# A change to a kernel

A Trainium2 kernel in raw Bass. Each change is traced through the code before it is run; then its result is given, and at the end why.

## The inputs

From the reference program:

~~~python
kernel_name = 'mk_decoder_preln_d1_seqx_r4_f0cea7'
~~~

The reference program's inputs, by name, type and shape:

~~~text
x: float32 [4, 1024, 256]
ctx_768: float32 [4, 77, 192]
L0_attn_W_in: float32 [1088, 256]
L0_attn_dw_weight: float32 [512, 4]
L0_attn_dw_bias: float32 [512]
L0_attn_W_bc: float32 [4096, 512]
L0_attn_W_out: float32 [256, 512]
L0_attn_skip: float32 [512]
L0_attn_A_log: float32 [32, 32]
L0_attn_dt_bias: float32 [32]
L0_xattn_wq: float32 [256, 256]
L0_xattn_bq: float32 [256]
L0_xattn_wk: float32 [192, 256]
L0_xattn_bk: float32 [256]
L0_xattn_wv: float32 [192, 256]
L0_xattn_bv: float32 [256]
L0_xattn_wo: float32 [256, 256]
L0_xattn_bo: float32 [256]
L0_ffn_sW1: float32 [1, 256, 1024]
L0_ffn_sb1: float32 [1, 1024]
L0_ffn_sW2: float32 [1, 1024, 256]
L0_ffn_sb2: float32 [1, 256]
L0_ffn_rW1: float32 [15, 256, 512]
L0_ffn_rb1: float32 [15, 512]
L0_ffn_rW2: float32 [15, 512, 256]
L0_ffn_rb2: float32 [15, 256]
L0_ffn_gW: float32 [256, 15]
L0_ffn_gb: float32 [15]
~~~

## The kernel

This version passes the check below. Parts that the changes do not touch are left out, as marked.

~~~python
from contextlib import ExitStack
import numpy as np
import concourse.bass as bass
# ... lines 4 to 9 stand in the diff
P = 128
B, T, DM = 4, 1024, 256
NTOK = B * T
DI, H, N, DH = 512, 32, 32, 16
KCONV = 4
L = 64
CH = 4
UT = CH * L
NU = NTOK // UT
TT = UT // P
NT = NTOK // P
UPB = T // UT
G, J = 8, 4
# ... lines 23 to 25 left out
class Signal:
    def __init__(self, sem, per):
        self.sem, self.per = sem, per
    def wait(self, eng, u, k):
        eng.wait_ge(self.sem, k if u is None else u * self.per + k)
def constants():
    c = {}
    c["ident"] = np.eye(P, dtype=np.float32)
    jn = np.arange(P) // N
    c["sel4"] = (jn[:, None] == np.arange(J)[None]).astype(np.float32)
    c["blockd"] = (jn[:, None] == (np.arange(J * DH) // DH)[None]).astype(np.float32)
    h = np.arange(64) % H
    c["selh"] = (h[:, None, None] == (np.arange(G)[:, None] * J + jn[None])[None]).astype(np.float32)
    c["causal"] = (np.arange(L)[None] >= (np.arange(P) % L)[:, None]).astype(np.float32)
    r = np.ones((P, 2 * CH * L), np.float32)
    r[:, ::L] = 0
    c["resetm"] = r
    c["contm"] = np.tile((np.arange(NU) % UPB != 0).astype(np.float32)[None], (P, 1))
# ... lines 44 to 49 stand in the diff
PA = PT // P
PBANKS = 5
SV, SW = 16.0, 64.0
PRING = [("xT", 0), ("xT", 1)] + [("val", m) for m in range(4)] + [("par",)]
PRING += [("gate", a) for a in range(PA)] + [("vt", a) for a in range(PA)]
PIDX = {k: i for i, k in enumerate(PRING)}
assert len(PRING) % PBANKS == 0
def projections(nc, d, x, st):
    with ExitStack() as ctx:
        def sb(name, shape, dt=F32):
            return ctx.enter_context(nc.sbuf_tensor("p_" + name, shape, dt))
        def ps(name, shape):
            return ctx.enter_context(nc.psum_tensor("pp_" + name, shape, F32))
        def sem(name):
            return ctx.enter_context(nc.semaphore("p_" + name))
        ident = sb("ident", [P, P])
# ... lines 66 to 71 left out
        mv = sb("mv", [P, NT, 2])
        std = sb("std", [P, NT])
        rstd = sb("rstd", [P, NT])
        xn = sb("xn", [P, 2, PA, DM])
        xnt = sb("xnt", [P, 2, PT])
# ... lines 77 to 86 left out
        w_loaded = sem("w_loaded")
        NW = 4
# ... lines 89 to 93 left out
        xn_ready = Signal(sem("xn_ready"), 1)
# ... lines 95 to 104 left out
        stored = [Signal(sem(f"stored{i}"), 16 * 4) for i in range(2)]
        w_in = sem("w_in")
# ... lines 107 to 120 left out
        block = ctx.enter_context(nc.Block())
        @block.sync
        def _(sp):
            sp.dma_start(xt[:], x.rearrange("(n p) m -> p n m", p=P)).then_inc(x_in, 16)
            for dst, src in ((ident[:], d["ident"]), (win[:], d["W_in"].rearrange("(k p) o -> p k o", p=P)),
                             (convw[:], d["dw_weight"].rearrange("(k p) c -> p k c", p=P)),
                             (convb[:], d["conv_bias"])):
                sp.dma_start(dst, src).then_inc(w_loaded, 16)
            def body(u, par, i):
                raw_ready.wait(sp, u, 1)
                for q in range(2):
                    sp.dma_start(st["raw"][q, bass.ds(i, 1), :, par * PT:(par + 1) * PT].rearrange("a h t -> h (a t)"),
                                 rawp[q * H:(q + 1) * H, :]).then_inc(raw_out.sem, 16)
                sg_ready.wait(sp, u, PA)
                sp.dma_start(st["sg"].rearrange("(u a p) m -> u p a m", a=PA, p=P)[u], sg[:, par]) \
                    .then_inc(stored[par].sem, 16)
                vtok_ready.wait(sp, u, 2 * PA)
                sp.dma_start(st["vtok"].rearrange("(u a p) m -> u p a m", a=PA, p=P)[u], vtok[:, par]) \
                    .then_inc(stored[par].sem, 16)
                vlo_ready.wait(sp, u, 1)
                for v in range(2):
                    sp.dma_start(st["vhl"][2 * u + v], vhl[:, par, :, :, v * UT:(v + 1) * UT]) \
                        .then_inc(stored[par].sem, 16)
            passes(sp, body)
            for s in stored:
                sp.wait_ge(s.sem, 64 * (NPASS // 2) + 64)
            sp.wait_ge(raw_out.sem, 32 * NPASS + 32)
        @block.tensor
        def _(pe):
            pe.wait_ge(w_loaded, 16 * NW)
            def body(u, par, i):
# ... lines 152 to 159 left out
                xn_ready.wait(pe, u, 1)
# ... lines 161 to 192 left out
        def _(act):
# ... lines 194 to 201 left out
            def body(u, par, i):
# ... lines 203 to 227 left out
        def _(pool):
            for i in range(DI // P):
                pool.dma_start(wf[:], wv[i]).then_inc(w_in, 16)
                pool.wait_ge(w_in, 16 * i + 16)
                nc.gpsimd.tensor_scalar(whl[:, 0], wf[:], SW, None, ALU.mult).then_inc(whi_ready, 1)
                pool.wait_ge(whi_ready, 2 * i + 1)
                nc.gpsimd.tensor_scalar(wf[:], wf[:], SW, None, ALU.mult).then_inc(whi_ready, 1)
                pool.wait_ge(whi_ready, 2 * i + 2)
                nc.gpsimd.tensor_tensor(whl[:, 1], wf[:], whl[:, 0], ALU.subtract).then_inc(wlo_ready, 1)
                pool.wait_ge(wlo_ready, i + 1)
                pool.dma_start(wov[i], whl[:]).then_inc(w_out, 16)
                pool.wait_ge(w_out, 16 * i + 16)
        @block.vector
        def _(dve):
# ... lines 242 to 257 left out
            def body(u, par, i):
                dve.sem_clear(step)
                chain = [0]
                def link(ins):
                    chain[0] += 1
                    ins.then_inc(step, 1)
                    dve.wait_ge(step, chain[0])
# ... lines 265 to 289 left out
def parameters(nc, d, st):
    with ExitStack() as ctx:
        def sb(name, shape):
            return ctx.enter_context(nc.sbuf_tensor("q_" + name, shape, F32))
        def sem(name):
            return ctx.enter_context(nc.semaphore("q_" + name))
        NC = T // L
        ident = sb("ident", [P, P])
# ... lines 298 to 300 left out
        ones = sb("ones", [P, T])
# ... lines 302 to 312 left out
        stored = sem("stored")
        step = sem("step")
        block = ctx.enter_context(nc.Block())
        @block.sync
        def _(sp):
            sp.dma_start(ident[:], d["ident"]).then_inc(loaded, 16)
            sp.dma_start(dtb[:], d["dt_bias_b"]).then_inc(loaded, 16)
            for q in range(2):
                sp.dma_start(raw[:, q, :], st["raw"][q].rearrange("b h t -> (b h) t")).then_inc(loaded, 16)
            sp.wait_ge(q_ready, 1)
            for b in range(B):
                r = slice(b * H, (b + 1) * H)
                us = slice(b * UPB, (b + 1) * UPB)
                for q in range(4):
                    sp.dma_start(st["q4"][us, q].rearrange("c h t -> h c t"),
                                 q4[r, q].rearrange("h (c t) -> h c t", c=UPB)).then_inc(stored, 16)
                sp.dma_start(st["qend"][us].rearrange("u h c -> h u c"),
                             qx[r].rearrange("h (u c) -> h u c", u=UPB)).then_inc(stored, 16)
            sp.wait_ge(pts_ready, 6)
            sp.dma_start(st["ptok"].rearrange("(b c) p q a h -> p (b c) (q a h)", b=B),
                         pts[:].rearrange("p b c q a h -> p (b c) (q a h)")).then_inc(stored, 16)
            sp.wait_ge(stored, 16 * (5 * B + 1))
        @block.tensor
        def _(pe):
            pe.wait_ge(loaded, 64)
            pe.wait_ge(q_ready, 1)
            for q in range(3):
                for n in range(8):
                    mm = pe.transpose(tp[:, 2 * q + n // 4, n % 4, :], qd[:, q, n * P:(n + 1) * P], ident[:])
                    if n % 4 == 3:
                        mm.then_inc(t_full, 1)
        @block.scalar
        def _(act):
            act.wait_ge(loaded, 64)
            nc.scalar.activation(raw[:, 0, :], raw[:, 0, :], ACT.Exp, bias=dtb[:, 0:1]).then_inc(act_ready, 1)
            nc.scalar.activation(raw[:, 1, :], raw[:, 1, :], ACT.Tanh, scale=0.5).then_inc(act_ready, 1)
            for q in range(3):
                for half in range(2):
                    act.wait_ge(t_full, 2 * q + half + 1)
                    for a in range(TT):
                        ins = nc.scalar.copy(
                            pts[:, :, 2 * half:2 * half + 2, q, a, :],
                            tp[:, 2 * q + half, a::TT, :].rearrange("p c (b h) -> p b c h", b=B))
                    ins.then_inc(pts_ready, 1)
        @block.vector
        def _(dve):
            V = nc.vector
            chain = [0]
            def link(ins):
                chain[0] += 1
                ins.then_inc(step, 1)
                dve.wait_ge(step, chain[0])
# ... lines 365 to 405 left out
def mixer(nc, d, st, x, x1):
    with ExitStack() as ctx:
        def sb(name, shape, dt=F32):
            return ctx.enter_context(nc.sbuf_tensor(name, shape, dt))
        def ps(name, shape):
            return ctx.enter_context(nc.psum_tensor(name, shape, F32))
        def sem(name):
            return ctx.enter_context(nc.semaphore(name))
        ident = sb("ident", [P, P])
# ... lines 415 to 472 left out
        yp_bank = ps("yp", [P, 512])
        ssp = ssp_bank[:, 0:G * TT * 2 * J].rearrange("p (g a v j) -> p g a v j", g=G, a=TT, v=2)
        yp = yp_bank[:, 0:TT * J * DH].rearrange("p (a e) -> p a e", a=TT)
        kp = ps("kp", [P, 4, 512])
        w_loaded = sem("w_loaded")
        NW = 12
# ... lines 479 to 506 left out
        h_ready = Signal(sem("h_ready"), 4 * CH + 1)
# ... lines 508 to 532 left out
        block = ctx.enter_context(nc.Block())
# ... lines 534 to 593 left out
        def _(pe):
# ... lines 595 to 733 left out
        def _(act):
# ... lines 735 to 738 left out
            def coefs(o, g):
                for q in range(2):
                    src = o[:, q * UT:(q + 1) * UT].rearrange("p (c t) -> p c t", c=CH)
                    dst = coef[:, :, q, g * CH:(g + 1) * CH].rearrange("p t c -> p c t")
# ... lines 743 to 749 left out
            with act.Fori(0, NU) as u:
# ... lines 751 to 767 left out
                for s in range(G + 2):
# ... lines 769 to 774 left out
                    if s >= 2:
# ... lines 776 to 779 left out
                        for odd in range(2):
                            o = take(("G", g, odd))
                            for j in range(J):
                                r = slice(N * j, N * j + N)
                                src = o[r, 0:TT * 2 * J * DH].rearrange("p (a v e) -> p a v e", a=TT, v=2)
# ... lines 785 to 812 left out
        def _(pool):
# ... lines 814 to 864 left out
        def _(dve):
            chain = [0]
            def link(ins):
                chain[0] += 1
                ins.then_inc(step, 1)
                dve.wait_ge(step, chain[0])
# ... lines 871 to 881 left out
            with dve.Fori(0, NU) as u:
# ... lines 883 to 913 left out
                def input_side(g):
# ... lines 915 to 920 left out
                    V.tensor_tensor(bt[:, g, 1, :], m2[:, 0, :], m1[:, 0, :], ALU.subtract).then_inc(bt_ready.sem, 1)
                    bt_ready.wait(dve, u, g + 1)
                for s in range(G + 1):
# ... lines 924 to 933 left out
                    if s % 2 == 1:
# ... lines 935 to 937 left out
                        V.tensor_tensor_scan(pi, resetm[:], pi, 0.0, ALU.mult, ALU.add).then_inc(scan_ready.sem, 1)
# ... lines 939 to 954 left out
                def output_side(g):
# ... lines 956 to 964 left out
                    V.tensor_tensor(ct[:, g % 3], ct[:, g % 3], m2[:], ALU.add).then_inc(ct_ready.sem, 1)
                    ct_ready.wait(dve, u, g + 1)
                def mask(g):
                    k_ready.wait(dve, u, g + 1)
                    if g == 0:
                        h_ready.wait(dve, u, h_ready.per)
# ... lines 971 to 992 left out
                o_ready.wait(dve, u, TT)
                V.tensor_tensor(x1s[:], kp[:, 0:TT, 0:DM], x1s[:], ALU.add).then_inc(x1_ready.sem, 1)
def attention(nc, d, x, x1):
    st = {k: nc.dram_tensor(k + "_scratch", shape, dt).ap() for k, shape, dt in (
        ("raw", (2, B, H, T), F32), ("sg", (NTOK, DI), F32), ("vtok", (NTOK, DI), F32),
        ("vhl", (NU, P, 2, 4, UT), F16), ("whl", (P, 2, 4, H * 4 * N), F16),
        ("q4", (NU, 4, H, UT), F32), ("qend", (NU, H, CH), F32), ("ptok", (NU, P, 3, TT, H), F32))}
    projections(nc, d, x, st)
    parameters(nc, d, st)
    mixer(nc, d, st, x, x1)
# ... lines 1003 to 1009 stand in the diff
    for s in range(XT + 3):
        if 1 <= s <= XT:
            tiles.append(("O", s - 1))
        if 2 <= s <= XT + 1:
            tiles.append(("oT", s - 2))
        if s >= 3:
            tiles.append(("out", s - 3))
    return tiles
XRING = cross_ring()
XIDX = {k: i for i, k in enumerate(XRING)}
assert len(XRING) % 2 == 0
def cross_attention(nc, d, x1, xres):
    with ExitStack() as ctx:
        def sb(name, shape):
            return ctx.enter_context(nc.sbuf_tensor("x_" + name, shape, F32))
        def ps(name, shape):
            return ctx.enter_context(nc.psum_tensor("xp_" + name, shape, F32))
        def sem(name):
            return ctx.enter_context(nc.semaphore("x_" + name))
        ident = sb("ident", [P, P])
        parity = sb("parity", [P, 2])
        ones = sb("ones", [1, P])
# ... lines 1032 to 1048 left out
        mv = sb("mv", [P, XT, 2])
        std = sb("std", [P, XT])
        rstd = sb("rstd", [P, XT])
        xn = sb("xn", [P, XT, DM])
        xnt = sb("xnt", [P, 2, T])
        qt = sb("qt", [P, 2, T])
        mx = sb("mx", [P, 2, 4, 4])
# ... lines 1056 to 1063 left out
        w_loaded = sem("w_loaded")
        NW = 13
        eps_ready = sem("eps_ready")
# ... lines 1067 to 1072 left out
        rstd_ready = Signal(sem("rstd_ready"), 1)
        xn_ready = Signal(sem("xn_ready"), XT)
# ... lines 1075 to 1095 left out
        block = ctx.enter_context(nc.Block())
        @block.sync
        def _(sp):
            for dst, src in (
                    (ident[:], d["ident"]), (parity[:], d["parity"]), (ones[:], d["onesrow"]),
                    (wq[:], d["wq"].rearrange("(k p) o -> p k o", p=P)),
                    (wo[:], d["wo"].rearrange("(k p) o -> p k o", p=P)),
                    (wka[:], d["wk"][0:P]), (wkb[:], d["wk"][P:DC]), (wva[:], d["wv"][0:P]), (wvb[:], d["wv"][P:DC]),
                    (bq[:], d["bq"]), (bk[:], d["bk"]), (bv[:], d["bv"]), (bo[:], d["bo"])):
                sp.dma_start(dst, src).then_inc(w_loaded, 16)
            sp.sem_inc(kv_taken.sem, 1)
            with sp.Fori(0, B) as b:
                kv_taken.wait(sp, b, 1)
                sp.dma_start(xres[:, bass.ds(b * XT, XT), :], x1v[:, bass.ds(b * XT, XT), :]).then_inc(x_in.sem, 16)
                sp.dma_start(ca[:], d["ctxT"][bass.ds(b, 1), 0:P].rearrange("a p s -> p (a s)")).then_inc(c_in.sem, 16)
                sp.dma_start(cb[:], d["ctxT"][bass.ds(b, 1), P:DC].rearrange("a p s -> p (a s)")) \
                    .then_inc(c_in.sem, 16)
        @block.tensor
        def _(pe):
            pe.wait_ge(w_loaded, 16 * NW)
            pe.wait_ge(eps_ready, 2)
            with pe.Fori(0, B) as b:
# ... lines 1118 to 1133 left out
                pe.matmul(o[0:SK, 0:DM], ones[:, 0:SK], bv[:], start=False, stop=True).then_inc(ring_full.sem, 1)
# ... lines 1135 to 1153 left out
                for s in range(XT + 3):
# ... lines 1155 to 1189 left out
                    if s >= 3:
# ... lines 1191 to 1195 left out
                        pe.matmul(o[:, 0:DM], ones[:], bo[:], start=False, stop=True).then_inc(ring_full.sem, 1)
                x2_ready.wait(pe, b, XT)
        @block.scalar
        def _(act):
            act.wait_ge(w_loaded, 16 * NW)
            act.wait_ge(eps_ready, 2)
            with act.Fori(0, B) as b:
# ... lines 1203 to 1207 left out
                for m in range(2):
                    nc.scalar.activation(kraw[:, m, :], o[:, m * SK:(m + 1) * SK], ACT.Identity,
                                         bias=bk[:, m:m + 1]).then_inc(kraw_ready.sem, 1)
# ... lines 1211 to 1214 left out
                nc.scalar.activation(std[:], mv[:, :, 1], ACT.Sqrt, bias=epsln[:, 0:1]).then_inc(std_ready.sem, 1)
# ... lines 1216 to 1224 left out
                for s in range(XT + 2):
                    if 1 <= s <= XT:
                        i = s - 1
                        for q in range(4):
# ... lines 1229 to 1231 left out
                            nc.scalar.activation(pt[:, i % 2, 4 * q:4 * q + 4, :],
                                                 ptp[0:SK, q % 2, :].rearrange("p (h t) -> p h t", h=4),
                                                 ACT.Exp, scale=DQ ** -0.5).then_inc(pt_ready.sem, 1)
# ... lines 1235 to 1240 left out
        def _(dve):
            V = nc.vector
            V.memset(epsln[:], EPS_LN).then_inc(eps_ready, 1)
            V.memset(va[:], 1.0).then_inc(eps_ready, 1)
            dve.wait_ge(w_loaded, 16 * NW)
            with dve.Fori(0, B) as b:
# ... lines 1247 to 1256 left out
                V.reciprocal(rstd[:], std[:]).then_inc(rstd_ready.sem, 1)
                rstd_ready.wait(dve, b, 1)
                for i in range(XT):
                    V.tensor_scalar(xn[:, i, :], xres[:, bass.ds(b * XT + i, 1), :].rearrange("p a m -> p (a m)"),
                                    mv[:, i, 0:1], rstd[:, i:i + 1], ALU.subtract, ALU.mult).then_inc(xn_ready.sem, 1)
# ... lines 1262 to 1265 left out
                for s in range(XT + 3):
                    if s < XT:
                        s_full.wait(dve, b, s + 1)
                        sc = sp_[:, :, 0:4 * SK].rearrange("p r (q k) -> p r q k", q=4)
                        V.tensor_reduce(mx[:, s % 2], sc, AX.X, ALU.max).then_inc(mx_ready.sem, 1)
# ... lines 1271 to 1274 left out
                    if 1 <= s <= XT:
# ... lines 1276 to 1278 left out
                        V.reciprocal(rec[:], o[:, :, DQ]).then_inc(rec_ready.sem, 1)
                        rec_ready.wait(dve, b, i + 1)
                        V.tensor_tensor(osb[:, i % 2].rearrange("p (h e) -> p h e", h=16), o[:, :, 0:DQ],
                                        rec[:].unsqueeze(2).broadcast_to([P, 16, DQ]), ALU.mult) \
                            .then_inc(o_ready.sem, 1)
                    if s >= 3:
                        i = s - 3
                        ring_full.wait(dve, b, XIDX[("out", i)] + 1)
                        xr = xres[:, bass.ds(b * XT + i, 1), :].rearrange("p a m -> p (a m)")
                        V.tensor_tensor(xr, ring[:, XIDX[("out", i)] % 2, 0:DM], xr, ALU.add).then_inc(x2_ready.sem, 1)
        @block.gpsimd
        def _(pool):
# ... lines 1291 to 1345 stand in the diff
        b2_full = sem("b2_full")
        w_in = [sem(f"w_in{i}") for i in range(2)]
        h_full = sem("h_full")
# ... lines 1349 to 1360 stand in the diff
            def load(e, par):
                sp.dma_start(w1[:, par], d["W1"][bass.ds(e, 1)].rearrange("a (k p) f -> p (a k) f", p=P)) \
                    .then_inc(w_in[par], 16)
# ... lines 1364 to 1385 stand in the diff
            for i in range(NT):
                pe.wait_ge(xn_ready, i + 1)
# ... lines 1388 to 1394 stand in the diff
                if i >= 2:
                    pe.wait_ge(lg_ready, i - 1)
                o = yp[:, i % 2, 0:NE]
# ... lines 1398 to 1409 stand in the diff
                        pe.wait_ge(acc_ready, i - 2)
# ... lines 1411 to 1440 stand in the diff
            nc.scalar.activation(std[:], mv[:, :, 1], ACT.Sqrt, bias=epsln[:, 0:1]).then_inc(std_ready, 1)
            act.wait_ge(w_loaded, 16 * NW)
            for i in range(NT):
                act.wait_ge(xt_full, i + 1)
                nc.scalar.copy(xnt[:, :, i * P:(i + 1) * P], hp[:, i % 2, 0:2 * P].rearrange("p (k t) -> p k t", k=2)) \
                    .then_inc(xnt_ready, 1)
# ... lines 1447 to 1475 stand in the diff
            chain = [0]
            def link(ins):
# ... lines 1478 to 1485 stand in the diff
            link(ins)
            for i in range(NT):
                ins = V.bn_aggr(mv[:, i, :], bst[:, i, :])
            ins.then_inc(mv_ready, 1)
# ... lines 1490 to 1534 stand in the diff
    if stage > 1:
        with nc.sbuf_tensor("xres", [P, NT, DM], F32) as xres:
            cross_attention(nc, d, x1, xres)
            experts(nc, d, xres, out)
def layouts(inputs):
    r = {"x": inputs["x"]}
    w = np.asarray(inputs["L0_attn_W_in"])
    order = np.concatenate([np.arange(2 * DI), 2 * DI + 2 * np.arange(H), 2 * DI + 2 * np.arange(H) + 1])
    r["W_in"] = w[order].T
    w = np.asarray(inputs["L0_attn_W_bc"]).reshape(G, J, 4, N, DI)
# ... lines 1545 to 1554 left out
    for k in ("wq", "wk"):
        r[k] = inputs["L0_xattn_" + k]
    r["wv"] = np.asarray(inputs["L0_xattn_wv"])[:, cols]
    r["bv"] = np.asarray(inputs["L0_xattn_bv"])[cols][None]
    r["wo"] = np.asarray(inputs["L0_xattn_wo"])[cols]
    r["bo"] = np.asarray(inputs["L0_xattn_bo"])[None]
    for k in ("bq", "bk"):
        r[k] = np.asarray(inputs["L0_xattn_" + k]).reshape(2, P).T
    ffn = {k[7:]: np.asarray(v) for k, v in inputs.items() if k.startswith("L0_ffn_")}
    r["gW"], r["gb"] = ffn["gW"], ffn["gb"][None]
# ... lines 1565 to 1572 stand in the diff
    import numpy as _np
    import concourse.bacc as _bacc
    from concourse import mybir as _mybir
    from concourse.bass_utils import run_bass_kernel_spmd as _run
    nc = _bacc.Bacc("TRN2", target_bir_lowering=False, num_devices=1)
    arrays, args = {}, {}
    for name, a in layouts(inputs).items():
        arrays[f"in_{name}_dram"] = a
        args[name] = nc.dram_tensor(f"in_{name}_dram", a.shape, _mybir.dt.from_np(a.dtype), kind="ExternalInput").ap()
    out = nc.dram_tensor("out_0_dram", (B, T, DM), F32, kind="ExternalOutput").ap()
# ... lines 1583 to 1585 left out
~~~

## The check

Each version is built for the chip and then run in the instruction-level simulator with its race detector on. The run must end, and the outputs must be finite and agree with the reference within bounds. A version can fail by a data race, a semaphore race, a deadlock, NaN or inf, wrong values, a read of memory that it has not written, or a refusal by the build. The simulator fills memory that was never written with NaN and refuses most reads of bytes that still belong to an earlier tile.

## Change 1, to the kernel above

~~~diff
--- before.py
+++ after.py
@@ -4,6 +4,7 @@
 from concourse import mybir
 F32 = mybir.dt.float32
 F16 = mybir.dt.float16
+I32 = mybir.dt.int32
 ALU = mybir.AluOpType
 ACT = mybir.ActivationFunctionType
 AX = mybir.AxisListType
@@ -44,6 +45,10 @@
     par = (np.arange(P) // 16) % 2
     c["parity"] = np.stack([par == 0, par == 1], 1).astype(np.float32)
     c["onesrow"] = np.ones((1, P), np.float32)
+    c["allones"] = np.ones((P, P), np.float32)
+    c["before"] = (np.arange(P)[:, None] < np.arange(P)[None]).astype(np.float32)
+    c["thr"] = np.tile(np.arange(NTOK // RT, dtype=np.float32)[None] * RT, (P, 1))
+    c["tids"] = np.arange(NRT + 2, dtype=np.float32)[None]
     return c
 PT = 512
 NPASS = NTOK // PT
@@ -1003,7 +1008,6 @@
 SK, DC = 77, 192
 DQ = DM // 16
 XT = T // P
-NE, NX, FF = 15, 17, 512
 def cross_ring():
     tiles = [("kT",), ("v",)] + [("xT", i) for i in range(XT // 2)]
     tiles += [("qT", m, i) for m in range(2) for i in range(T // 512)]
@@ -1291,55 +1295,90 @@
             with pool.Fori(0, B) as b:
                 ring_full.wait(pool, b, 2)
                 pool.sem_inc(kv_taken.sem, 1)
+NE, TOPK, FF = 15, 3, 512
+RT = 256
+NRT = (TOPK * NTOK + NE * (RT - 1)) // RT
+NROW = (NRT + 2) * RT
+XP = 24
 def experts(nc, d, xres, out):
     with ExitStack() as ctx:
-        def sb(name, shape):
-            return ctx.enter_context(nc.sbuf_tensor("f_" + name, shape, F32))
+        def sb(name, shape, dt=F32):
+            return ctx.enter_context(nc.sbuf_tensor("f_" + name, shape, dt))
         def ps(name, shape):
             return ctx.enter_context(nc.psum_tensor("fp_" + name, shape, F32))
         def sem(name):
             return ctx.enter_context(nc.semaphore("f_" + name))
+        xg = nc.dram_tensor("xg_scratch", (NROW, DM), F32).ap()
+        yg = nc.dram_tensor("yg_scratch", (NRT * RT, DM), F32).ap()
         NB = NTOK // 512
         ident = sb("ident", [P, P])
         ones = sb("ones", [1, P])
+        before = sb("before", [P, P])
+        allones = sb("allones", [P, P])
+        thr = sb("thr", [P, NTOK // RT])
+        tids = sb("tids", [1, NRT + 2])
         gw = sb("gw", [P, 2, NE])
         gb = sb("gb", [1, NE])
         b1 = sb("b1", [P, 2, 4])
-        b2 = sb("b2", [NX, DM])
+        b2 = sb("b2", [NE + 1, DM])
         w1 = sb("w1", [P, 2, 2, FF])
         w2 = sb("w2", [P, 2, 4, DM])
         epsln = sb("epsln", [P, 1])
+        zeros = sb("zeros", [P, NROW * DM // P // 8])
         bst = sb("bst", [P, NT, 6])
         mv = sb("mv", [P, NT, 2])
         std = sb("std", [P, NT])
         rstd = sb("rstd", [P, NT])
-        xn = sb("xn", [P, 2, DM])
+        xn = sb("xn", [P, NT, DM])
         xnt = sb("xnt", [P, 2, NTOK])
         lg = sb("lg", [P, NT, NE])
-        nmx = sb("nmx", [P, NT])
+        mx = sb("mx", [P, NT])
         sm = sb("sm", [P, NT])
-        pr = sb("pr", [P, 2, 24])
-        top = sb("top", [P, 8])
-        rest = sb("rest", [P, 24])
-        gate = sb("gate", [P, NT, NX])
-        gt = sb("gt", [NX, 2, P])
+        pr = sb("pr", [P, NT, XP])
+        top = sb("top", [P, NT, 8])
+        rest = sb("rest", [P, NT, XP])
+        mask = sb("mask", [P, NT, NE])
+        gate = sb("gate", [P, NT, NE + 1])
+        gt = sb("gt", [NE + 1, 2, P])
+        off = sb("off", [P, NT + 1, NE])
+        cmp_ = sb("cmp", [P, NE, NTOK // RT])
+        incl = sb("incl", [P, NE + 1])
+        ntl = sb("ntl", [P, NE])
+        first = sb("first", [P, NE])
+        sv = sb("sv", [P, NT, NE])
+        s8 = sb("s8", [P, NT, 8])
+        rowid = sb("rowid", [P, NT, TOPK], I32)
+        eq = sb("eq", [P, NT, NE])
+        gk = sb("gk", [P, TOPK, NT])
+        tcmp = sb("tcmp", [1, NRT + 2, NE])
+        tef = sb("tef", [1, NRT + 2])
+        te = sb("te", [1, NRT + 2], I32)
         hT = sb("hT", [P, 2, 4, 512])
+        xr = sb("xr", [P, 2, 2, DM])
+        xrt = sb("xrt", [P, 2, 2, RT])
+        yr = sb("yr", [P, 2, 2, DM])
         hp = ps("h", [P, 4, 512])
         yp = ps("y", [P, 4, 512])
         w_loaded = sem("w_loaded")
+        NW = 9
         mv_ready = sem("mv_ready")
         std_ready = sem("std_ready")
-        rstd_ready = sem("rstd_ready")
-        eps_ready = sem("eps_ready")
+        zeros_ready = sem("zeros_ready")
+        zeroed = sem("zeroed")
         xn_ready = sem("xn_ready")
         xt_full = sem("xt_full")
         xnt_ready = sem("xnt_ready")
         lg_full = sem("lg_full")
         lg_ready = sem("lg_ready")
+        cent_ready = sem("cent_ready")
         prob_ready = sem("prob_ready")
         step = sem("step")
-        nmx_ready = sem("nmx_ready")
         gate_ready = sem("gate_ready")
+        cum_full = sem("cum_full")
+        cum_used = sem("cum_used")
+        te_ready = sem("te_ready")
+        rowid_ready = sem("rowid_ready")
+        scattered = sem("scattered")
         gt_full = sem("gt_full")
         gt_ready = sem("gt_ready")
         acc_ready = sem("acc_ready")
@@ -1349,12 +1388,26 @@
         h_ready = sem("h_ready")
         y_full = sem("y_full")
         y_used = sem("y_used")
+        xr_in = [sem(f"xr_in{i}") for i in range(2)]
+        xrt_full = sem("xrt_full")
+        xrt_ready = sem("xrt_ready")
+        hr_full = sem("hr_full")
+        hr_ready = sem("hr_ready")
+        yr_full = sem("yr_full")
+        yr_ready = sem("yr_ready")
+        yr_out = [sem(f"yr_out{i}") for i in range(2)]
+        gathered = sem("gathered")
+        combined = sem("combined")
         stored = sem("stored")
-        NW = 5
+        outv = out.rearrange("(n p) m -> p n m", p=P)
+        xgv = xg.rearrange("(t a p) m -> t p a m", a=2, p=P)
+        ygv = yg.rearrange("(t a p) m -> t p a m", a=2, p=P)
+        zv = xg.rearrange("(q p a) m -> q p (a m)", q=8, p=P)
         block = ctx.enter_context(nc.Block())
         @block.sync
         def _(sp):
-            for dst, src in ((ident[:], d["ident"]), (ones[:], d["onesrow"]),
+            for dst, src in ((ident[:], d["ident"]), (ones[:], d["onesrow"]), (before[:], d["before"]),
+                             (allones[:], d["allones"]), (thr[:], d["thr"]), (tids[:], d["tids"]),
                              (gw[:], d["gW"].rearrange("(k p) e -> p k e", p=P)), (gb[:], d["gb"]),
                              (b2[:], d["b2"])):
                 sp.dma_start(dst, src).then_inc(w_loaded, 16)
@@ -1364,22 +1417,49 @@
                 sp.dma_start(w2[:, par], d["W2"][bass.ds(e, 1)].rearrange("a (k p) f -> p (a k) f", p=P)) \
                     .then_inc(w_in[par], 16)
                 sp.dma_start(b1[:, par], d["b1"][bass.ds(e, 1)].rearrange("a p f -> p (a f)")).then_inc(w_in[par], 16)
-            load(0, 0)
-            load(1, 1)
-            with sp.Fori(0, 7) as i:
+            load(NE, 0)
+            load(NE + 1, 1)
+            sp.wait_ge(zeros_ready, 1)
+            for q in range(8):
+                sp.dma_start(zv[q], zeros[:]).then_inc(zeroed, 16)
+            def load_routed(t, par):
+                load(sp.value_load(te[0:1, bass.ds(t, 1)], min_val=0, max_val=NE - 1), par)
+                sp.dma_start(xr[:, par], xgv[t]).then_inc(xr_in[par], 16)
+            sp.wait_ge(te_ready, 1)
+            sp.wait_ge(scattered, 16 * NT * TOPK)
+            for par in range(2):
+                sp.wait_ge(y_full, (par + 1) * 2 * NB + 4)
+                load_routed(par, par)
+            with sp.Fori(0, NRT // 2) as i:
                 for par in range(2):
-                    sp.wait_ge(y_full, (2 * i + par + 1) * (2 * NB) + 4)
-                    load(2 * i + par + 2, par)
-            sp.wait_ge(y_full, 15 * 2 * NB + 4)
-            load(16, 0)
-            sp.wait_ge(y_used, NX * 2 * NB + 4)
-            sp.dma_start(out.rearrange("(n p) m -> p n m", p=P), xres[:]).then_inc(stored, 16)
-            sp.wait_ge(stored, 16)
-        def all_experts(eng, body):
-            with eng.Fori(0, 8) as i:
-                for par in range(2):
-                    body(2 * i + par, par, i)
-            body(16, 0, 8)
+                    t = 2 * i + par
+                    sp.wait_ge(yr_full, t + 3)
+                    load_routed(t + 2, par)
+                    sp.wait_ge(yr_ready, t + 3)
+                    sp.dma_start(ygv[t], yr[:, par]).then_inc(yr_out[par], 16)
+            for c in range(8):
+                sp.wait_ge(combined, NT * (TOPK - 1) + 4 * c + 4)
+                sp.dma_start(outv[:, 4 * c:4 * c + 4, :], xres[:, 4 * c:4 * c + 4, :]).then_inc(stored, 16)
+            sp.wait_ge(stored, 16 * 8)
+        @block.gpsimd
+        def _(pool):
+            pool.wait_ge(zeroed, 16 * 8)
+            pool.wait_ge(xn_ready, NT)
+            pool.wait_ge(rowid_ready, 1)
+            for n in range(NT):
+                for k in range(TOPK):
+                    pool.indirect_dma_start(xg, bass.IndirectOffsetOnAxis(ap=rowid[:, n, k:k + 1], axis=0),
+                                            xn[:, n, :], None).then_inc(scattered, 16)
+            pool.wait_ge(scattered, 16 * NT * TOPK)
+            for par in range(2):
+                pool.wait_ge(yr_out[par], 16 * (NRT // 2) + 16)
+            for k in range(TOPK):
+                for n in range(NT):
+                    if k > 0:
+                        pool.wait_ge(combined, (k - 1) * NT + n + 1)
+                    pool.indirect_dma_start(xn[:, n, :], None, yg,
+                                            bass.IndirectOffsetOnAxis(ap=rowid[:, n, k:k + 1], axis=0)) \
+                        .then_inc(gathered, 16)
         @block.tensor
         def _(pe):
             pe.wait_ge(w_loaded, 16 * NW)
@@ -1388,7 +1468,7 @@
                 if i >= 2:
                     pe.wait_ge(xnt_ready, i - 1)
                 for k in range(2):
-                    mm = pe.transpose(hp[:, i % 2, k * P:(k + 1) * P], xn[:, i % 2, k * P:(k + 1) * P], ident[:])
+                    mm = pe.transpose(hp[:, i % 2, k * P:(k + 1) * P], xn[:, i, k * P:(k + 1) * P], ident[:])
                 mm.then_inc(xt_full, 1)
             for i in range(NT):
                 pe.wait_ge(xnt_ready, i + 1)
@@ -1398,12 +1478,16 @@
                 for k in range(2):
                     pe.matmul(o, xnt[:, k, i * P:(i + 1) * P], gw[:, k, :], start=(k == 0), stop=False)
                 pe.matmul(o, ones[:], gb[:], start=False, stop=True).then_inc(lg_full, 1)
+            pe.wait_ge(gate_ready, 1)
+            pe.wait_ge(lg_ready, NT)
+            flat = mask[:].rearrange("p n e -> p (n e)")
+            pe.matmul(yp[:, 0, 0:NT * NE], before[:], flat, start=True, stop=True)
+            pe.matmul(yp[:, 1, 0:NT * NE], allones[:], flat, start=True, stop=True).then_inc(cum_full, 1)
             for i in range(NT + 1):
                 if i < NT:
-                    pe.wait_ge(gate_ready, i + 1)
                     if i >= 2:
                         pe.wait_ge(gt_ready, i - 1)
-                    pe.transpose(hp[0:NX, i % 2, 0:P], gate[:, i, :], ident[:]).then_inc(gt_full, 1)
+                    pe.transpose(hp[0:NE + 1, i % 2, 0:P], gate[:, i, :], ident[:]).then_inc(gt_full, 1)
                 if i >= 1:
                     pe.wait_ge(gt_ready, i)
                     if i >= 3:
@@ -1411,30 +1495,59 @@
                     pe.matmul(yp[:, 2 + (i - 1) % 2, 0:DM], gt[:, (i - 1) % 2, :], b2[:], start=True, stop=True) \
                         .then_inc(b2_full, 1)
             pe.wait_ge(acc_ready, NT)
+            pe.wait_ge(cum_used, 1)
             pe.sem_inc(y_full, 4)
-            def expert(e, par, k_e):
-                pe.wait_ge(w_in[par], 48 * k_e + 48)
-                for nb in range(NB + 1):
-                    if nb < NB:
+            for e in range(2):
+                pe.wait_ge(w_in[e], 48)
+                with pe.Fori(0, NB // 2) as ib:
+                    for q in range(2):
+                        nb = 2 * ib + q
                         for f in range(4):
-                            pe.wait_ge(h_ready, (e * NB + nb) * 4 + f + 1)
+                            pe.wait_ge(h_ready, nb * 4 + (e * NB * 4 + f + 1))
                             for k in range(2):
-                                mm = pe.matmul(hp[:, f, :], w1[:, par, k, f * P:(f + 1) * P],
-                                               xnt[:, k, nb * 512:(nb + 1) * 512], start=(k == 0), stop=(k == 1))
+                                mm = pe.matmul(hp[:, f, :], w1[:, e, k, f * P:(f + 1) * P],
+                                               xnt[:, k, bass.ds(nb * 512, 512)], start=(k == 0), stop=(k == 1))
                             mm.then_inc(h_full, 1)
-                    if nb >= 1:
-                        q = nb - 1
-                        pe.wait_ge(h_ready, (e * NB + q) * 4 + 8)
+                        pe.wait_ge(h_ready, nb * 4 + (e * NB * 4 + 8))
                         for a in range(4):
                             if a % 2 == 0:
-                                pe.wait_ge(y_used, (e * NB + q) * 2 + a // 2 + 1)
+                                pe.wait_ge(y_used, nb * 2 + (e * NB * 2 + a // 2 + 1))
                             for f in range(4):
-                                mm = pe.matmul(yp[:, 2 * (q % 2) + a // 2, (a % 2) * DM:(a % 2 + 1) * DM],
-                                               hT[:, q % 2, f, a * P:(a + 1) * P], w2[:, par, f, :],
+                                mm = pe.matmul(yp[:, 2 * q + a // 2, (a % 2) * DM:(a % 2 + 1) * DM],
+                                               hT[:, q, f, a * P:(a + 1) * P], w2[:, e, f, :],
                                                start=(f == 0), stop=(f == 3))
                             if a % 2 == 1:
                                 mm.then_inc(y_full, 1)
-            all_experts(pe, expert)
+            pe.wait_ge(h_ready, 2 * NB * 4 + 4)
+            pe.wait_ge(y_used, 2 * NB * 2 + 4)
+            pe.sem_inc(yr_full, 2)
+            def turn(par):
+                for k in range(2):
+                    for a in range(2):
+                        mm = pe.transpose(yp[:, 2 + par, k * RT + a * P:k * RT + (a + 1) * P],
+                                          xr[:, par, a, k * P:(k + 1) * P], ident[:])
+                mm.then_inc(xrt_full, 1)
+            pe.wait_ge(xr_in[0], 16)
+            turn(0)
+            with pe.Fori(0, NRT // 2) as i:
+                for par in range(2):
+                    t = 2 * i + par
+                    pe.wait_ge(xrt_ready, t + 1)
+                    pe.wait_ge(w_in[par], i * 48 + 96)
+                    for f in range(4):
+                        pe.wait_ge(hr_ready, t * 4 + f + 1)
+                        for k in range(2):
+                            mm = pe.matmul(hp[:, f, 0:RT], w1[:, par, k, f * P:(f + 1) * P], xrt[:, par, k, :], start=(k == 0), stop=(k == 1))
+                        mm.then_inc(hr_full, 1)
+                    pe.wait_ge(xr_in[1 - par], i * 16 + (par * 16 + 16))
+                    turn(1 - par)
+                    pe.wait_ge(yr_ready, t + 1)
+                    pe.wait_ge(hr_ready, t * 4 + 8)
+                    for a in range(2):
+                        for f in range(4):
+                            mm = pe.matmul(yp[:, par, a * DM:(a + 1) * DM], hT[:, par, f, a * P:(a + 1) * P],
+                                           w2[:, par, f, :], start=(f == 0), stop=(f == 3))
+                    mm.then_inc(yr_full, 1)
         @block.scalar
         def _(act):
             act.wait_ge(mv_ready, 1)
@@ -1447,29 +1560,40 @@
             for i in range(NT):
                 act.wait_ge(lg_full, i + 1)
                 nc.scalar.copy(lg[:, i, :], yp[:, i % 2, 0:NE]).then_inc(lg_ready, 1)
-            act.wait_ge(nmx_ready, 1)
-            def gates_out(i):
+            act.wait_ge(cent_ready, 1)
+            nc.scalar.activation(lg[:], lg[:], ACT.Exp).then_inc(prob_ready, 1)
+            for i in range(NT):
                 act.wait_ge(gt_full, i + 1)
                 if i >= 2:
                     act.wait_ge(b2_full, i - 1)
-                nc.scalar.copy(gt[:, i % 2, :], hp[0:NX, i % 2, 0:P]).then_inc(gt_ready, 1)
-            for i in range(NT):
-                if i >= 2:
-                    act.wait_ge(gate_ready, i - 1)
-                nc.scalar.activation(pr[:, i % 2, 0:NE], lg[:, i, :], ACT.Exp, bias=nmx[:, i:i + 1],
-                                     accum_out=sm[:, i:i + 1]).then_inc(prob_ready, 1)
-                if i >= 1:
-                    gates_out(i - 1)
-            gates_out(NT - 1)
+                nc.scalar.copy(gt[:, i % 2, :], hp[0:NE + 1, i % 2, 0:P]).then_inc(gt_ready, 1)
             act.sem_inc(h_ready, 4)
-            def expert(e, par, k_e):
-                for nb in range(NB):
-                    act.wait_ge(y_full, (e * NB + nb) * 2 + 2)
+            act.sem_inc(hr_ready, 4)
+            for e in range(2):
+                with act.Fori(0, NB // 2) as ib:
+                    for q in range(2):
+                        nb = 2 * ib + q
+                        act.wait_ge(y_full, nb * 2 + (e * NB * 2 + 2))
+                        for f in range(4):
+                            act.wait_ge(h_full, nb * 4 + (e * NB * 4 + f + 1))
+                            nc.scalar.activation(hT[:, q, f, :], hp[:, f, :], ACT.Gelu,
+                                                 bias=b1[:, e, f:f + 1]).then_inc(h_ready, 1)
+            act.wait_ge(y_full, 2 * NB * 2 + 4)
+            def turned(par):
+                nc.scalar.copy(xrt[:, par], yp[:, 2 + par, :].rearrange("p (k t) -> p k t", k=2)) \
+                    .then_inc(xrt_ready, 1)
+            act.wait_ge(xrt_full, 1)
+            turned(0)
+            with act.Fori(0, NRT // 2) as i:
+                for par in range(2):
+                    t = 2 * i + par
+                    act.wait_ge(yr_full, t + 1)
                     for f in range(4):
-                        act.wait_ge(h_full, (e * NB + nb) * 4 + f + 1)
-                        nc.scalar.activation(hT[:, nb % 2, f, :], hp[:, f, :], ACT.Gelu,
-                                             bias=b1[:, par, f:f + 1]).then_inc(h_ready, 1)
-            all_experts(act, expert)
+                        act.wait_ge(hr_full, t * 4 + f + 1)
+                        nc.scalar.activation(hT[:, par, f, 0:RT], hp[:, f, 0:RT], ACT.Gelu,
+                                             bias=b1[:, par, f:f + 1]).then_inc(hr_ready, 1)
+                    act.wait_ge(xrt_full, t + 2)
+                    turned(1 - par)
         @block.vector
         def _(dve):
             V = nc.vector
@@ -1478,8 +1602,11 @@
                 chain[0] += 1
                 ins.then_inc(step, 1)
                 dve.wait_ge(step, chain[0])
+            V.memset(zeros[:], 0.0).then_inc(zeros_ready, 1)
             V.memset(pr[:], -1.0)
             V.memset(gate[:], 1.0)
+            V.memset(off[:], 0.0)
+            V.memset(incl[:], 0.0)
             link(V.memset(epsln[:], EPS_LN))
             for i in range(NT):
                 ins = V.bn_stats(bst[:, i, :], xres[:, i, :])
@@ -1490,45 +1617,91 @@
             dve.wait_ge(std_ready, 1)
             link(V.reciprocal(rstd[:], std[:]))
             for i in range(NT):
-                if i >= 2:
-                    dve.wait_ge(xt_full, i - 1)
-                V.tensor_scalar(xn[:, i % 2, :], xres[:, i, :], mv[:, i, 0:1], rstd[:, i:i + 1],
+                V.tensor_scalar(xn[:, i, :], xres[:, i, :], mv[:, i, 0:1], rstd[:, i:i + 1],
                                 ALU.subtract, ALU.mult).then_inc(xn_ready, 1)
-                dve.wait_ge(xn_ready, i + 1)
-                ins = V.tensor_tensor(xres[:, i, :], xres[:, i, :], xn[:, i % 2, :], ALU.add)
+            dve.wait_ge(xn_ready, NT)
+            for i in range(0, NT, 4):
+                ins = V.tensor_tensor(xres[:, i:i + 4, :], xres[:, i:i + 4, :], xn[:, i:i + 4, :], ALU.add)
             link(ins)
+            dve.wait_ge(w_loaded, 16 * NW)
             dve.wait_ge(lg_ready, NT)
-            link(V.tensor_reduce(nmx[:], lg[:], AX.X, ALU.max))
-            V.tensor_scalar(nmx[:], nmx[:], -1.0, None, ALU.mult).then_inc(nmx_ready, 1)
-            for i in range(NT + 1):
-                if i < NT:
-                    dve.wait_ge(prob_ready, i + 1)
-                    link(V.reciprocal(sm[:, i:i + 1], sm[:, i:i + 1]))
-                    link(V.tensor_scalar(pr[:, i % 2, 0:NE], pr[:, i % 2, 0:NE], sm[:, i:i + 1], None, ALU.mult))
-                    link(V.max(top[:], pr[:, i % 2, :]))
-                    link(V.memset(top[:, 3:8], -1.0))
-                    link(V.match_replace(rest[:], top[:], pr[:, i % 2, :], 0.0))
-                    V.tensor_tensor(gate[:, i, 0:NE], pr[:, i % 2, 0:NE], rest[:, 0:NE], ALU.subtract) \
-                        .then_inc(gate_ready, 1)
-                if i >= 1:
-                    dve.wait_ge(b2_full, i)
-                    V.tensor_tensor(xres[:, i - 1, :], yp[:, 2 + (i - 1) % 2, 0:DM], xres[:, i - 1, :], ALU.add) \
-                        .then_inc(acc_ready, 1)
-            dve.wait_ge(gate_ready, NT)
+            def per(v, k):
+                return v.unsqueeze(2).broadcast_to([P, v.shape[1], k])
+            def each(v, k):
+                return v.unsqueeze(1).broadcast_to([v.shape[0], k, v.shape[1]])
+            link(V.tensor_reduce(mx[:], lg[:], AX.X, ALU.max))
+            V.tensor_tensor(lg[:], lg[:], per(mx[:], NE), ALU.subtract).then_inc(cent_ready, 1)
+            dve.wait_ge(prob_ready, 1)
+            link(V.tensor_reduce(sm[:], lg[:], AX.X, ALU.add))
+            link(V.reciprocal(sm[:], sm[:]))
+            link(V.tensor_tensor(pr[:, :, 0:NE], lg[:], per(sm[:], NE), ALU.mult))
+            for i in range(NT):
+                ins = V.max(top[:, i, :], pr[:, i, :])
+            link(ins)
+            link(V.memset(top[:, :, TOPK:8], -1.0))
+            for i in range(NT):
+                ins = V.match_replace(rest[:, i, :], top[:, i, :], pr[:, i, :], -1.0)
+            link(ins)
+            link(V.tensor_scalar(mask[:], rest[:, :, 0:NE], 0.0, None, ALU.is_lt))
+            V.tensor_tensor(gate[:, :, 0:NE], pr[:, :, 0:NE], mask[:], ALU.mult).then_inc(gate_ready, 1)
+            dve.wait_ge(cum_full, 1)
+            cum = yp[:, 0, 0:NT * NE].rearrange("p (n e) -> p n e", n=NT)
+            tot = yp[:, 1, 0:NT * NE].rearrange("p (n e) -> p n e", n=NT)
+            for n in range(NT):
+                link(V.tensor_tensor(off[:, n + 1, :], tot[:, n, :], off[:, n, :], ALU.add))
+            link(V.tensor_tensor(cmp_[:], per(off[:, NT, :], NTOK // RT), each(thr[:], NE), ALU.is_gt))
+            link(V.tensor_reduce(ntl[:], cmp_[:], AX.X, ALU.add))
+            for e in range(NE):
+                link(V.tensor_tensor(incl[:, e + 1:e + 2], incl[:, e:e + 1], ntl[:, e:e + 1], ALU.add))
+            link(V.tensor_tensor(tcmp[:], tids[:].unsqueeze(2).broadcast_to([1, NRT + 2, NE]),
+                                 each(incl[0:1, 1:], NRT + 2), ALU.is_ge))
+            link(V.tensor_reduce(tef[:], tcmp[:], AX.X, ALU.add))
+            V.tensor_scalar(te[:], tef[:], NE - 1.0, None, ALU.min).then_inc(te_ready, 1)
+            link(V.tensor_scalar(first[:], incl[:, 0:NE], float(RT), 1.0, ALU.mult, ALU.add))
+            V.tensor_tensor(sv[:], cum, off[:, 0:NT, :], ALU.add).then_inc(cum_used, 1)
+            dve.wait_ge(cum_used, 1)
+            link(V.tensor_tensor(sv[:], sv[:], each(first[:], NT), ALU.add))
+            link(V.tensor_tensor(sv[:], sv[:], mask[:], ALU.mult))
+            for n in range(NT):
+                ins = V.max(s8[:, n, :], sv[:, n, :])
+            link(ins)
+            V.tensor_scalar(rowid[:], s8[:, :, 0:TOPK], 1.0, None, ALU.subtract).then_inc(rowid_ready, 1)
+            for k in range(TOPK):
+                link(V.tensor_tensor(eq[:], sv[:], per(s8[:, :, k], NE), ALU.is_equal))
+                link(V.tensor_tensor(eq[:], eq[:], gate[:, :, 0:NE], ALU.mult))
+                link(V.tensor_reduce(gk[:, k, :], eq[:], AX.X, ALU.add))
+            for i in range(NT):
+                dve.wait_ge(b2_full, i + 1)
+                V.tensor_tensor(xres[:, i, :], yp[:, 2 + i % 2, 0:DM], xres[:, i, :], ALU.add).then_inc(acc_ready, 1)
+            dve.wait_ge(acc_ready, NT)
             dve.sem_inc(y_used, 4)
-            def expert(e, par, k_e):
-                for nb in range(NB):
-                    for half in range(2):
-                        n2 = (e * NB + nb) * 2 + half
-                        dve.wait_ge(y_full, n2 + 5)
-                        dve.wait_ge(y_used, n2 + 1)
-                        for a in range(2):
-                            i = nb * 4 + half * 2 + a
-                            ins = V.scalar_tensor_tensor(
-                                xres[:, i, :], yp[:, 2 * (nb % 2) + half, a * DM:(a + 1) * DM],
-                                gate[:, i, bass.ds(e, 1)], xres[:, i, :], ALU.mult, ALU.add)
-                        ins.then_inc(y_used, 1)
-            all_experts(dve, expert)
+            for e in range(2):
+                with dve.Fori(0, NB // 2) as ib:
+                    for q in range(2):
+                        nb = 2 * ib + q
+                        for half in range(2):
+                            dve.wait_ge(y_full, nb * 2 + (e * NB * 2 + half + 5))
+                            dve.wait_ge(y_used, nb * 2 + (e * NB * 2 + half + 1))
+                            xr2 = xres[:, bass.ds(nb * 4 + half * 2, 2), :]
+                            V.tensor_tensor(xr2, yp[:, 2 * q + half, :].rearrange("p (a m) -> p a m", a=2),
+                                            xr2, ALU.add).then_inc(y_used, 1)
+            for s in yr_out:
+                dve.sem_inc(s, 16)
+            dve.sem_inc(yr_ready, 2)
+            with dve.Fori(0, NRT // 2) as i:
+                for par in range(2):
+                    t = 2 * i + par
+                    dve.wait_ge(yr_full, t + 3)
+                    dve.wait_ge(yr_out[par], i * 16 + 16)
+                    V.tensor_copy(yr[:, par], yp[:, par, :].rearrange("p (a m) -> p a m", a=2)).then_inc(yr_ready, 1)
+            dve.wait_ge(y_used, 2 * NB * 2 + 4)
+            for k in range(TOPK):
+                for n in range(NT):
+                    dve.wait_ge(gathered, 16 * (k * NT + n + 1))
+                    if k > 0:
+                        dve.wait_ge(combined, (k - 1) * NT + n + 1)
+                    V.scalar_tensor_tensor(xres[:, n, :], xn[:, n, :], gk[:, k, n:n + 1], xres[:, n, :],
+                                           ALU.mult, ALU.add).then_inc(combined, 1)
 def program(nc, d, out, stage=3):
     x1 = nc.dram_tensor("x1_scratch", (NTOK, DM), F32).ap() if stage > 1 else out
     attention(nc, d, d["x"].rearrange("b t m -> (b t) m"), x1)
@@ -1565,8 +1738,8 @@
     sw1 = ffn["sW1"][0].reshape(DM, 2, FF).transpose(1, 0, 2)
     r["W1"] = np.concatenate([ffn["rW1"], sw1])
     r["W2"] = np.concatenate([ffn["rW2"], ffn["sW2"][0].reshape(2, FF, DM)])
-    r["b1"] = np.concatenate([ffn["rb1"], ffn["sb1"][0].reshape(2, FF)]).reshape(NX, 4, P).transpose(0, 2, 1)
-    r["b2"] = np.concatenate([ffn["rb2"], ffn["sb2"], np.zeros((1, DM), np.float32)])
+    r["b1"] = np.concatenate([ffn["rb1"], ffn["sb1"][0].reshape(2, FF)]).reshape(NE + 2, 4, P).transpose(0, 2, 1)
+    r["b2"] = np.concatenate([ffn["rb2"], ffn["sb2"]])
     r.update(constants())
     return {k: np.ascontiguousarray(v) for k, v in r.items()}
 def kernel(**inputs):
~~~

### Trace

1. Hunks in order.
- `I32`, and the constants `allones`, `before`, `thr`, `tids`.
- `NX` goes; `TOPK=3`, `RT=256`, NRT = 16113//256 = 62, NROW = 64*256 = 16384.
- `experts` gains DRAM `xg`, `yg`, routing tiles, `xr`/`xrt`/`yr`, and new semaphores; `eps_ready`, `nmx_ready`, `rstd_ready` go.
- SP: zero `xg`, load shared weights first, then routed tiles by `te`. Pool: 96 scatters, 96 gathers.
- PE: prefix counts in `yp` banks 0 and 1, bias matmuls in banks 2 and 3, shared loop, routed loop. ACT: one Exp, then matching loops. DVE: routing, combine.
- Layouts: `b1` has 17 rows, `b2` 16.

2. Space. xres, xn and xnt take 32768 each, zeros and hT 16384 each, w1 and w2 8192 each, and xr/xrt/yr 12288: 159744 bytes. The rest is near 32 KiB. The total near 188 KiB is well under 208 KiB. PSUM stays at eight banks.

3. Start-up waits. `epsln` is written under `link`, before `mv_ready` releases ACT, so removing `eps_ready` opens nothing. DVE now reads `thr` and `tids`, and `dve.wait_ge(w_loaded, 16 * NW)` with NW=9 and nine DMAs covers them.

4. Routing values. `before[k,m]=k<m` as stationary operand gives exclusive counts; 480 columns fit one bank. `off` runs over 32 tiles, `thr` holds 0..3840, so `ntl` is ceil(count/256). `first = incl*256+1`, so `sv` is slot plus one and zero elsewhere. `max` needs at least eight elements and has 15. The three largest minus one are distinct rows. The tile total cannot pass 62, so `yg` with 62*256 rows holds every row id. `te` for tiles 62 and 63 is clamped to 14, and those `xg` rows are zero.

5. Are the masks right? `top[:, :, 3:8] = -1` and the padding is -1, replaced by -1; only the top three real probabilities become negative. `mask` is `rest < 0`. Bias: 15 gates plus a one column match the 16 rows of `b2`. These agree.

6. Bank use in the gate phase. DVE reads `yp` banks 0 and 1 while PE writes 2 and 3 and `hp` 0 and 1. For bias matmul j, `acc_ready >= j-1` holds the bank. Before shared experts PE waits `acc_ready` 32 and `cum_used` 1. The `tot` reads are linked before `cum_used`. No overlap of a bank remains.

7. Shared experts, e=0. At nb=0 `h_ready` 1..4 passes on ACT's added 4; the gate copies are covered by PE's `gt_ready` 32. At nb=3, f=0 PE needs 13 = 4+8+1, the copy of nb=2. For hT, ACT at nb=3 needs `y_full` 8 = 4+4, two blocks finished. The last totals are h_ready 68 and y_used 36, exactly the waits that follow. Weight slot par is reloaded after `y_full` 20 and 36, the ends of each expert.

8. Routed loop. t=0: `w_in[0]` 96 = 48+48, `xr_in[0]` 16. At t=0 the next turn needs `xr_in[1]` 16. At t=31 (i=15, par=1) it needs `xr_in[0]` 272, seventeen loads, t=0..32. At t=61 it needs 512, 32 loads, t=0..62. `load_routed(t+2)` waits `yr_full` t+3, which is 2 plus the finish of t. DVE's copy at i waits `yr_out` 16i+16; the added 16 plus i stores give that. Pool's 512 is 16 plus 31 stores. SP, PE, ACT and DVE each wait only on earlier trips, so no cycle. Two parity semaphores keep each in-flight load on its own counter.

9. Scatter. Pool waits `zeroed` 128, `xn_ready` 32, `rowid_ready` 1. 96 DMAs go out without waits between; their rows are distinct by step 4. Could a checker that goes by the whole `xg` pattern call them overlapping? The printed lines do not decide it. Both waits on `scattered` are for 1536, the full sum, so partial counts do not matter.

10. Gather. The lines:
`pool.indirect_dma_start(xn[:, n, :], None, yg, ...).then_inc(gathered, 16)` and `dve.wait_ge(gathered, 16 * (k * NT + n + 1))`.
For k=0 there is no `combined` wait, so 32 gathers are issued back to back on one semaphore. DVE's first wait is for 16. Is that 16 surely gather 0? The Trainium skill's DMA page says each of the engines posts its own +1 and that DMAs through the same engine are not ordered; a wait for 16(k+1) on a shared semaphore can pass while DMA k is still landing, because DMA k+1's early completions fill the count.
Thus fifteen increments of gather 0 and one of gather 1 meet the wait of 16, and `V.scalar_tensor_tensor(xres[:, n, :], xn[:, n, :], ...)` may read `xn[:, 0]` while it is being written.

11. Does anything else order them? `combined` gates only k=1 and k=2: gather (1,0) waits for combine (0,0), and gather (1,1) only for combine (0,1), so gather (1,1) can already be in flight at DVE's wait for 16*33, which does not count it, and intermediate waits such as 16*33 stay ambiguous too. Only the last wait, 1536, needs all increments. No line gives each gather its own counter. Contrast `w_in`, `xr_in` and `yr_out`, split by parity. The finding stands.

12. Combine otherwise: each `xn[:, n]` is rewritten after `combined (k-1)*32+n+1`; the scatters' reads ended at 1536. The stores wait 64+4c+4, the last 96 = `combined`'s total. These are sound.

13. Weighing. Arithmetic, banks and the routed pipeline hold. The certain weak spot is the intermediate wait on `gathered`, which different unordered DMA increments can meet; the stale `xn` read is its consequence. The scatter into one DRAM tensor is a lesser doubt. The forecast is a semaphore race at DVE's first wait on `gathered`; it would pass only if the simulator keeps one queue's DMAs in order.

Verdict before the run: it fails with a semaphore race (chance of passing: 30 in 100).

### Result

The version failed with a semaphore race.

~~~text
SemaphoreRace: DVE (I-7930) waits for semaphore $236 f_gathered >= 16, which can be met by Pool (I-5734) (incremented it to 16) and also by Pool (I-5776) (incremented it to 240): on hardware the wait may pass after either.
~~~

## Trying a fix

Step 10 found this. DVE's `f_gathered >= 16` is its first gather wait; Pool (I-5734) brings the count to 16 and Pool (I-5776) to 240, fifteen gathers of 16. A repair needs one counter per gather in flight, reused only after its combine.

~~~diff
--- before.py
+++ after.py
@@ -1397,5 +1397,5 @@
         yr_ready = sem("yr_ready")
         yr_out = [sem(f"yr_out{i}") for i in range(2)]
-        gathered = sem("gathered")
+        gathered = [sem(f"gathered{i}") for i in range(4)]
         combined = sem("combined")
         stored = sem("stored")
@@ -1456,9 +1456,10 @@
             for k in range(TOPK):
                 for n in range(NT):
-                    if k > 0:
-                        pool.wait_ge(combined, (k - 1) * NT + n + 1)
+                    g = k * NT + n
+                    if g >= 4:
+                        pool.wait_ge(combined, g - 3)
                     pool.indirect_dma_start(xn[:, n, :], None, yg,
                                             bass.IndirectOffsetOnAxis(ap=rowid[:, n, k:k + 1], axis=0)) \
-                        .then_inc(gathered, 16)
+                        .then_inc(gathered[g % 4], 16)
         @block.tensor
         def _(pe):
@@ -1698,5 +1699,6 @@
             for k in range(TOPK):
                 for n in range(NT):
-                    dve.wait_ge(gathered, 16 * (k * NT + n + 1))
+                    g = k * NT + n
+                    dve.wait_ge(gathered[g % 4], 16 * (g // 4 + 1))
                     if k > 0:
                         dve.wait_ge(combined, (k - 1) * NT + n + 1)
~~~

Gather g is issued only after combine g - 4, which follows DVE's wait on the same counter, so no later increment can meet an earlier wait. The new `combined` wait also covers the old reuse of `xn[:, n]`, since g - 3 exceeds g - 31. No cycle arises: combine g - 4 needs only earlier gathers. Three more semaphores are needed, and $236 leaves likely room. The remaining risk is a fault hidden behind the first, chiefly the 96 unordered scatters into `xg`. Chance of passing: 82 in 100.

The patched version passed the check.

The pass confirms the four counters and shows that the checker accepts the 96 scatters into `xg`; the patched version was not run on a chip. The patch cures the race. It gives up overlap: at most four gathers are in flight, where round k=0 had none held back. "A repair needs one counter per gather in flight" is too strong, since a counter shared by several gathers is sound when every wait takes their full sum. Nor must a counter's reuse wait for the combine: it is enough that the next gather on it is issued after the earlier one's full increment has arrived. The printed lines show no other place to mend.

## Why change 1 failed

The deciding rule is on the Trainium skill's DMA page: nothing orders DMAs across engines, and several in flight on one semaphore can fill a count early. The kernel before the change had neither gathers nor this semaphore. In `experts` it kept its token tiles in SBUF, so no combine waited for a DMA of `xn`.

A chip would be harmed too: `V.scalar_tensor_tensor` could read `xn[:, n, :]` before its gather has landed. The DMA page reports stale reads of this kind on trn2.

The trace in hindsight. The forecast before the run was right. Steps 10 and 11 decided it.

Step 8 errs in "each wait only on earlier trips": PE's `pe.wait_ge(hr_ready, t * 4 + 8)` needs ACT's four Gelus of the same trip t, and `sp.wait_ge(yr_full, t + 3)` needs trip t's own matmuls. The order within a trip is still acyclic, and the patched version keeps that loop.

Step 9's doubt about overlapping scatters into `xg` is settled for the checker: the patched version has the same scatters.

To carry over. When a change issues several DMAs without waits between them, check each intermediate wait on their shared semaphore: each increment of that semaphore must be one that the wait counts, or be ordered after the wait, or be ordered after the increments that the wait counts.
